# A change to a kernel

A Trainium2 kernel in raw Bass. Each change is traced through the code before it is run; then its result is given, and at the end why.

## The inputs

From the reference program:

~~~python
kernel_name = 'mk_dlrm_tower_d1_rec_r8_702ea5'
~~~

The reference program's inputs, by name, type and shape:

~~~text
r_dense_x: float32 [2048, 128]
ids: int32 [2048, 26]
tbl_0: float32 [1250, 128]
tbl_1: float32 [12500, 128]
tbl_2: float32 [1250, 128]
tbl_3: float32 [125000, 128]
tbl_4: float32 [1250, 128]
tbl_5: float32 [1250, 128]
tbl_6: float32 [1000, 128]
tbl_7: float32 [1000, 128]
tbl_8: float32 [12500, 128]
tbl_9: float32 [1000, 128]
tbl_10: float32 [1000, 128]
tbl_11: float32 [1000, 128]
tbl_12: float32 [1000, 128]
tbl_13: float32 [1250, 128]
tbl_14: float32 [12500, 128]
tbl_15: float32 [1000, 128]
tbl_16: float32 [1000, 128]
tbl_17: float32 [12500, 128]
tbl_18: float32 [12500, 128]
tbl_19: float32 [1000, 128]
tbl_20: float32 [12500, 128]
tbl_21: float32 [1250, 128]
tbl_22: float32 [1000, 128]
tbl_23: float32 [1250, 128]
tbl_24: float32 [1250, 128]
tbl_25: float32 [12500, 128]
W_top1: float32 [479, 512]
b_top1: float32 [512]
W_top2: float32 [512, 256]
b_top2: float32 [256]
W_top3: float32 [256, 1]
~~~

## The kernel

This version passes the check below.

~~~python
from contextlib import ExitStack
import concourse.bass as bass
from concourse import mybir
F32 = mybir.dt.float32
I32 = mybir.dt.int32
ALU = mybir.AluOpType
ACT = mybir.ActivationFunctionType
B, D, F = 2048, 128, 26
NF = F + 1
H1, H2 = 512, 256
P = 128
SLOT = 32
TILE = P
PAIR = 2 * TILE
STEPS = B // PAIR
S4 = P // SLOT
GROUPS = TILE // S4
QF = 4
QUADS = (NF + QF - 1) // QF
JB = 7
JS = S4 * JB
SETG = 8
SETS = GROUPS // SETG
BANKG = 4
N1, N2 = H1 // P, H2 // P
EVEN = {0: 0, 1: 4, 2: 7}
def quads_before(u, parity):
    return (QUADS * u + 1 - parity) // 2
def tower_kernel(nc, x, ids, tables, w1_pairs, w1_dense, w2, w3, b1, b2, out):
    ctx = ExitStack()
    with ctx:
        sb = lambda name, shape, dt=F32: ctx.enter_context(nc.sbuf_tensor(name, shape, dt))
        ps = lambda name, shape: ctx.enter_context(nc.psum_tensor(name, shape, F32))
        sem = lambda name: ctx.enter_context(nc.semaphore(name))
        ident = sb("ident", [P, P])
        w1z_sb = sb("w1z_sb", [P, JB, H1])
        w1x_sb = sb("w1x_sb", [P, H1])
        w2_sb = sb("w2_sb", [P, N1, H2])
        w3_sb = sb("w3_sb", [P, N2])
        b1_sb = sb("b1_sb", [P, N1])
        b2_sb = sb("b2_sb", [P, N2])
        idx = [sb(f"idx{u}", [P, F], I32) for u in range(2)]
        rows = [sb(f"rows{u}", [P, NF, D]) for u in range(2)]
        emb = [sb(f"emb{u}", [P, TILE, SLOT]) for u in range(2)]
        xT = sb("xT", [P, 2, S4, GROUPS])
        gram = [sb(f"gram{u}", [P, JS, GROUPS]) for u in range(2)]
        z = sb("z", [P, 2 * S4, JB, GROUPS])
        h1 = sb("h1", [P, N1, PAIR])
        h2 = sb("h2", [P, N2, PAIR])
        y_sb = sb("y_sb", [1, B])
        ps_t = [ps(f"ps_t{i}", [P, QF, TILE]) for i in range(2)]
        ps_g = [ps(f"ps_g{i}", [P, 2, 512]) for i in range(2)]
        ps_m = [ps(f"ps_m{i}", [P, 2, PAIR]) for i in range(2)]
        ident_made = sem("ident_made")
        weights_in = sem("weights_in")
        slots_zeroed = sem("slots_zeroed")
        room_seen = sem("room_seen")
        idx_in = [sem(f"idx_in{u}") for u in range(2)]
        x_in = [sem(f"x_in{u}") for u in range(2)]
        rows_in = [[sem(f"rows_in{u}_{k}") for k in range(QUADS)] for u in range(2)]
        quad_transposed = sem("quad_transposed")
        quad_moved = [sem("even_quad_moved"), sem("odd_quad_moved")]
        set_done = sem("set_done")
        set_moved = [sem("set_moved_dve"), sem("set_moved_act")]
        gram_spread = [sem(f"gram_spread{u}") for u in range(2)]
        w1_done = sem("w1_done")
        h1_made = sem("h1_made")
        w2_done = sem("w2_done")
        h2_made = sem("h2_made")
        w3_done = sem("w3_done")
        y_made = sem("y_made")
        y_out = sem("y_out")
        block = ctx.enter_context(nc.Block())
        x_t = x.rearrange("(t p) d -> t p d", p=TILE)
        ids_t = ids.rearrange("(t p) f -> t p f", p=TILE)
        out_row = out.rearrange("b o -> o b")
        quad_fields = [list(range(k * QF, min(NF, (k + 1) * QF))) for k in range(QUADS)]
        SPREADS = 16 * S4 * S4
        @block.gpsimd
        def _(pool):
            nc.gpsimd.memset(ident[:], 0.0).then_inc(ident_made, 1)
            pool.wait_ge(ident_made, 1)
            nc.gpsimd.affine_select(out=ident[:], in_=ident[:], compare_op=ALU.not_equal, fill=1.0, base=0,
                                    pattern=[[-1, P]], channel_multiplier=1).then_inc(ident_made, 1)
            def gather(t, first):
                for u in range(2):
                    pool.wait_ge(idx_in[u], 16 * t + 16)
                    for k in range(QUADS):
                        if not first:
                            pool.wait_ge(quad_transposed, 2 * QUADS * t - 2 * QUADS + QUADS * u + k + 1)
                            pool.sem_inc(room_seen, 1)
                        for f in quad_fields[k]:
                            if f < F:
                                pool.indirect_dma_start(
                                    out=rows[u][:, f, :], out_offset=None, in_=tables[f],
                                    in_offset=bass.IndirectOffsetOnAxis(ap=idx[u][:, f:f + 1], axis=0),
                                ).then_inc(rows_in[u][k], 16)
            gather(0, True)
            with pool.Fori(1, STEPS) as t:
                gather(t, False)
        @block.sync
        def _(sp):
            def load(t, u, first):
                if not first:
                    last = 16 * sum(f < F for f in quad_fields[-1])
                    sp.wait_ge(rows_in[u][QUADS - 1], last * t)
                sp.dma_start(idx[u][:], ids_t[2 * t + u]).then_inc(idx_in[u], 16)
                if not first:
                    sp.wait_ge(quad_transposed, 2 * QUADS * t - QUADS * (1 - u))
                sp.dma_start(rows[u][:, F, :], x_t[2 * t + u]).then_inc(x_in[u], 16)
            def spread(t, u, first):
                if not first and u == 0:
                    sp.wait_ge(w1_done, 2 * t)
                for e in range(2):
                    sp.wait_ge(set_moved[e], 2 * SETS * t + SETS * (u + 1))
                for s in range(S4):
                    for q in range(S4):
                        sp.dma_start(z[SLOT * q:SLOT * (q + 1), S4 * u + s, :, :],
                                     gram[u][SLOT * s:SLOT * (s + 1), JB * q:JB * (q + 1), :]
                                     ).then_inc(gram_spread[u], 16)
            def step(t, first, last):
                for u in range(2):
                    if not last:
                        load(t + 1, u, False)
                    spread(t, u, first)
            load(0, 0, True)
            load(0, 1, True)
            step(0, True, False)
            with sp.Fori(1, STEPS - 1) as t:
                step(t, False, False)
            step(STEPS - 1, False, True)
            sp.wait_ge(y_made, STEPS + 1)
            sp.dma_start(out_row, y_sb[:]).then_inc(y_out, 16)
            sp.wait_ge(y_out, 16)
        def move_quad(eng_wait, copy, t, u, k, first):
            m = QUADS * u + k
            eng_wait(quad_transposed, 2 * QUADS * t + m + 1)
            if k < 2:
                if not first:
                    eng_wait(set_done, 2 * SETS * t - 2 * SETS + SETS * (u + 1))
            n = len(quad_fields[k])
            dst = emb[u][:, :, k * QF:k * QF + n].rearrange("p b f -> p f b")
            if k == QUADS - 1:
                copy(xT[:, u], ps_t[m % 2][:, n - 1, :].rearrange("p (g s) -> p s g", s=S4))
            copy(dst, ps_t[m % 2][:, 0:n, :]).then_inc(quad_moved[m % 2], 1)
        def move_sets(eng_wait, copy, t, u, members, e, first):
            for c in range(SETS):
                eng_wait(set_done, 2 * SETS * t + SETS * u + c + 1)
                if c == 0 and not first:
                    eng_wait(gram_spread[u], SPREADS * t)
                for s in members:
                    for b in range(2):
                        src = ps_g[c % 2][SLOT * s:SLOT * (s + 1), b, 0:BANKG * S4 * NF].rearrange(
                            "p (g s j) -> p s j g", s=S4, j=NF)[:, s]
                        g0 = SETG * c + BANKG * b
                        last = copy(gram[u][SLOT * s:SLOT * (s + 1), 0:NF, g0:g0 + BANKG], src)
                last.then_inc(set_moved[e], 1)
        @block.vector
        def _(dve):
            nc.vector.memset(y_sb[:], 0.0).then_inc(y_made, 1)
            for u in range(2):
                nc.vector.memset(emb[u][:, :, NF:SLOT], 0.0)
                nc.vector.memset(gram[u][:, NF:JS, :], 0.0).then_inc(slots_zeroed, 1)
            def step(t, first):
                for u in range(2):
                    for k in range(QUADS):
                        if (QUADS * u + k) % 2 == 0:
                            move_quad(dve.wait_ge, nc.vector.tensor_copy, t, u, k, first)
                    move_sets(dve.wait_ge, nc.vector.tensor_copy, t, u, (0, 1), 0, first)
                    if u == 0 and not first:
                        finish(t - 1)
            def finish(t):
                dve.wait_ge(w3_done, t + 1)
                nc.vector.tensor_copy(y_sb[:, bass.ts(t, PAIR)].rearrange("o (u g s) -> o u s g", u=2, s=S4),
                                      ps_m[1][0:1, 0, :].rearrange("o (u s g) -> o u s g", u=2, s=S4)).then_inc(y_made, 1)
            step(0, True)
            with dve.Fori(1, STEPS) as t:
                step(t, False)
            finish(STEPS - 1)
        @block.scalar
        def _(act):
            for dst, src in ((b1_sb[:], b1), (b2_sb[:], b2), (w3_sb[:], w3), (w1z_sb[:], w1_pairs), (w1x_sb[:], w1_dense),
                             (w2_sb[:], w2)):
                act.dma_start(dst, src).then_inc(weights_in, 16)
            def layers(t):
                for n in range(N1):
                    act.wait_ge(w1_done, 2 * t + n // 2 + 1)
                    nc.scalar.activation(h1[:, n, :], ps_m[n // 2][:, n % 2, :], ACT.Relu,
                                         bias=b1_sb[:, n:n + 1]).then_inc(h1_made, 1)
            def layer2(t):
                act.wait_ge(w2_done, t + 1)
                for n in range(N2):
                    nc.scalar.activation(h2[:, n, :], ps_m[0][:, n, :], ACT.Relu,
                                         bias=b2_sb[:, n:n + 1]).then_inc(h2_made, 1)
            def step(t, first):
                for u in range(2):
                    for k in range(QUADS):
                        if u == 0 and k == QUADS - 1 and not first:
                            layers(t - 1)
                        if (QUADS * u + k) % 2 == 1:
                            move_quad(act.wait_ge, nc.scalar.copy, t, u, k, first)
                    move_sets(act.wait_ge, nc.scalar.copy, t, u, (2, 3), 1, first)
                    if u == 0 and not first:
                        layer2(t - 1)
            step(0, True)
            act.wait_ge(weights_in, 96)
            with act.Fori(1, STEPS) as t:
                step(t, False)
            layers(STEPS - 1)
            layer2(STEPS - 1)
        @block.tensor
        def _(pe):
            def transposes(t, u, k, first):
                m = QUADS * u + k
                if m >= 2 or not first:
                    pe.wait_ge(quad_moved[m % 2], QUADS * t + m // 2)
                pe.wait_ge(rows_in[u][k], 16 * sum(f < F for f in quad_fields[k]) * (t + 1))
                if k == QUADS - 1:
                    pe.wait_ge(x_in[u], 16 * t + 16)
                for i, f in enumerate(quad_fields[k]):
                    last = nc.tensor.transpose(ps_t[m % 2][:, i, :], rows[u][:, f, :], ident[:])
                last.then_inc(quad_transposed, 1)
            def products(t, u, first):
                for e in range(2):
                    pe.wait_ge(quad_moved[e], QUADS * t + quads_before(u + 1, e))
                for c in range(SETS):
                    if c >= 2 or u == 1 or not first:
                        for e in range(2):
                            pe.wait_ge(set_moved[e], 2 * SETS * t + SETS * u + c - 1)
                    for i in range(SETG):
                        g = SETG * c + i
                        o = (i % BANKG) * S4 * NF
                        last = nc.tensor.matmul(ps_g[c % 2][:, i // BANKG, o:o + S4 * NF],
                                                emb[u][:, S4 * g:S4 * (g + 1), :].rearrange("p s f -> p (s f)"),
                                                emb[u][:, S4 * g:S4 * (g + 1), 0:NF], start=True, stop=True)
                    last.then_inc(set_done, 1)
            def layer1(t):
                for u in range(2):
                    pe.wait_ge(gram_spread[u], SPREADS * t + SPREADS)
                for n in range(N1):
                    if n == N1 // 2:
                        pe.wait_ge(y_made, t + 1)
                    to, cols = ps_m[n // 2][:, n % 2, :], slice(P * n, P * (n + 1))
                    for jj in range(JB):
                        nc.tensor.matmul(to, w1z_sb[:, jj, cols], z[:, :, jj, :], start=jj == 0, stop=False)
                    last = nc.tensor.matmul(to, w1x_sb[:, cols], xT[:].rearrange("p u s g -> p (u s g)"), start=False, stop=True)
                    if n % 2:
                        last.then_inc(w1_done, 1)
            def layer2(t):
                for n in range(N2):
                    for c in range(N1):
                        if n == 0:
                            pe.wait_ge(h1_made, N1 * t + N1)
                        last = nc.tensor.matmul(ps_m[0][:, n, :], w2_sb[:, c, P * n:P * (n + 1)], h1[:, c, :],
                                                start=c == 0, stop=c == N1 - 1)
                last.then_inc(w2_done, 1)
            def layer3(t):
                pe.wait_ge(h2_made, N2 * t + N2)
                for n in range(N2):
                    last = nc.tensor.matmul(ps_m[1][0:1, 0, :], w3_sb[:, n:n + 1], h2[:, n, :], start=n == 0, stop=n == N2 - 1)
                last.then_inc(w3_done, 1)
            def step(t, first):
                for u in range(2):
                    for k in range(QUADS):
                        if u == 0 and k == QUADS - 1 and not first:
                            layer1(t - 1)
                        transposes(t, u, k, first)
                    products(t, u, first)
                    if u == 0 and not first:
                        layer2(t - 1)
                        layer3(t - 1)
            pe.wait_ge(ident_made, 2)
            pe.wait_ge(slots_zeroed, 2)
            pe.wait_ge(weights_in, 96)
            step(0, True)
            with pe.Fori(1, STEPS) as t:
                step(t, False)
            layer1(STEPS - 1)
            layer2(STEPS - 1)
            layer3(STEPS - 1)
def kernel(**inputs):
    import numpy as np
    import concourse.bacc as bacc
    from concourse.bass_utils import run_bass_kernel_spmd
    arrays = {name: np.ascontiguousarray(a) for name, a in inputs.items()}
    w1 = arrays.pop("W_top1")
    pairs = NF * (NF - 1) // 2
    i, j = np.triu_indices(NF, k=1)
    laid = np.zeros((S4, SLOT, JB, H1), w1.dtype)
    laid[j // JB, i, j % JB] = w1[:pairs]
    arrays["w1_pairs"] = laid.reshape(P, JB, H1)
    arrays["w1_dense"] = np.ascontiguousarray(w1[pairs:])
    arrays["w2"] = np.ascontiguousarray(arrays.pop("W_top2").reshape(N1, P, H2).transpose(1, 0, 2))
    arrays["w3"] = np.ascontiguousarray(arrays.pop("W_top3").reshape(N2, P).T)
    arrays["b1"] = np.ascontiguousarray(arrays.pop("b_top1").reshape(N1, P).T)
    arrays["b2"] = np.ascontiguousarray(arrays.pop("b_top2").reshape(N2, P).T)
    nc = bacc.Bacc("TRN2", target_bir_lowering=False, num_devices=1)
    ap = {name: nc.dram_tensor(name, a.shape, mybir.dt.from_np(a.dtype), kind="ExternalInput").ap()
          for name, a in arrays.items()}
    out = nc.dram_tensor("y", (B, 1), F32, kind="ExternalOutput").ap()
    tower_kernel(nc, ap["r_dense_x"], ap["ids"], [ap[f"tbl_{f}"] for f in range(F)], ap["w1_pairs"], ap["w1_dense"],
                 ap["w2"], ap["w3"], ap["b1"], ap["b2"], out)
    return run_bass_kernel_spmd(nc, [arrays], core_ids=[0]).results[0]["y"]
~~~

## The check

Each version is built for the chip and then run in the instruction-level simulator with its race detector on. The run must end, and the outputs must be finite and agree with the reference within bounds. A version can fail by a data race, a semaphore race, a deadlock, NaN or inf, wrong values, a read of memory that it has not written, or a refusal by the build. The simulator fills memory that was never written with NaN and refuses most reads of bytes that still belong to an earlier tile.

## Change 1, to the kernel above

~~~diff
--- before.py
+++ after.py
@@ -2,6 +2,7 @@
 import concourse.bass as bass
 from concourse import mybir
 F32 = mybir.dt.float32
+F32R = mybir.dt.float32r
 I32 = mybir.dt.int32
 ALU = mybir.AluOpType
 ACT = mybir.ActivationFunctionType
@@ -15,73 +16,138 @@
 STEPS = B // PAIR
 S4 = P // SLOT
 GROUPS = TILE // S4
-QF = 4
-QUADS = (NF + QF - 1) // QF
 JB = 7
 JS = S4 * JB
-SETG = 8
+GW = 256
+SETG = 4
 SETS = GROUPS // SETG
-BANKG = 4
 N1, N2 = H1 // P, H2 // P
-EVEN = {0: 0, 1: 4, 2: 7}
-def quads_before(u, parity):
-    return (QUADS * u + 1 - parity) // 2
-def tower_kernel(nc, x, ids, tables, w1_pairs, w1_dense, w2, w3, b1, b2, out):
+OH_FIELDS = (6, 7, 9, 10, 11, 12, 15)
+OH_ROWS = 1000
+KT = 8
+OH_P = OH_ROWS // KT
+KH = KT // 2
+NOH = len(OH_FIELDS)
+HALVES = 2 * NOH
+ITEMS = [list(range(i, min(NOH, i + 2))) for i in range(0, NOH, 2)]
+NI = len(ITEMS)
+GATHERED = tuple(f for f in range(F) if f not in OH_FIELDS)
+NG = len(GATHERED)
+XS = NG
+OS = NG + 1
+SLOT_OF = GATHERED + (F,) + OH_FIELDS
+QF = 4
+QUADS = (NG + 1) // QF
+assert QUADS * QF == NG + 1 and NI % 2 == 0
+def tower_kernel(nc, x, ids, ids_oh, gathered, oh_tables, w1_pairs, w1_dense, w2, w3, b1, b2, out):
     ctx = ExitStack()
     with ctx:
         sb = lambda name, shape, dt=F32: ctx.enter_context(nc.sbuf_tensor(name, shape, dt))
         ps = lambda name, shape: ctx.enter_context(nc.psum_tensor(name, shape, F32))
         sem = lambda name: ctx.enter_context(nc.semaphore(name))
         ident = sb("ident", [P, P])
-        w1z_sb = sb("w1z_sb", [P, JB, H1])
-        w1x_sb = sb("w1x_sb", [P, H1])
-        w2_sb = sb("w2_sb", [P, N1, H2])
+        row_of = sb("row_of", [P, KT], I32)
+        tab = sb("tab", [P, NOH, 2, KT, D], F32R)
+        w1_sb = sb("w1_sb", [P, 2, JB + 1, H1], F32R)
+        w2_sb = sb("w2_sb", [P, 2, N1, H2], F32R)
         w3_sb = sb("w3_sb", [P, N2])
         b1_sb = sb("b1_sb", [P, N1])
         b2_sb = sb("b2_sb", [P, N2])
         idx = [sb(f"idx{u}", [P, F], I32) for u in range(2)]
-        rows = [sb(f"rows{u}", [P, NF, D]) for u in range(2)]
-        emb = [sb(f"emb{u}", [P, TILE, SLOT]) for u in range(2)]
-        xT = sb("xT", [P, 2, S4, GROUPS])
+        rows = [sb(f"rows{u}", [P, NG + 1, D]) for u in range(2)]
+        ids_b = sb("ids_b", [P, NOH, PAIR], I32)
+        onehot = [sb(f"onehot{r}", [P, KH, PAIR], F32R) for r in range(2)]
+        emb = sb("emb", [P, GROUPS, 2, S4, SLOT], F32R)
+        emb_oh = sb("emb_oh", [P, NOH, TILE])
+        xz = sb("xz", [P, 2, 2, S4, GROUPS], F32R)
         gram = [sb(f"gram{u}", [P, JS, GROUPS]) for u in range(2)]
-        z = sb("z", [P, 2 * S4, JB, GROUPS])
+        zh = sb("zh", [P, 2 * S4, JB, GROUPS], F32R)
+        zl = sb("zl", [P, 2 * S4, JB, GROUPS], F32R)
         h1 = sb("h1", [P, N1, PAIR])
+        h1h = sb("h1h", [P, N1, PAIR], F32R)
+        h1l = sb("h1l", [P, N1, PAIR], F32R)
         h2 = sb("h2", [P, N2, PAIR])
-        y_sb = sb("y_sb", [1, B])
+        y_sb = sb("y_sb", [P, 2 * STEPS])
+        y_rows = sb("y_rows", [2 * STEPS, TILE])
         ps_t = [ps(f"ps_t{i}", [P, QF, TILE]) for i in range(2)]
-        ps_g = [ps(f"ps_g{i}", [P, 2, 512]) for i in range(2)]
+        ps_g = [ps(f"ps_g{i}", [P, SETG, GW]) for i in range(2)]
         ps_m = [ps(f"ps_m{i}", [P, 2, PAIR]) for i in range(2)]
-        ident_made = sem("ident_made")
-        weights_in = sem("weights_in")
-        slots_zeroed = sem("slots_zeroed")
+        consts_made = sem("consts_made")
+        small_in = sem("small_in")
+        chunk_in = [sem(f"chunk_in{r}") for r in range(4)]
+        chunk_h = sem("chunk_h")
+        chunk_l = sem("chunk_l")
+        pads_zeroed = sem("pads_zeroed")
         room_seen = sem("room_seen")
         idx_in = [sem(f"idx_in{u}") for u in range(2)]
+        ids_in = sem("ids_in")
         x_in = [sem(f"x_in{u}") for u in range(2)]
         rows_in = [[sem(f"rows_in{u}_{k}") for k in range(QUADS)] for u in range(2)]
+        onehot_made = sem("onehot_made")
+        onehot_used = sem("onehot_used")
+        item_h = sem("item_h")
+        item_l = sem("item_l")
+        held_h = sem("held_h")
+        held_l = sem("held_l")
         quad_transposed = sem("quad_transposed")
-        quad_moved = [sem("even_quad_moved"), sem("odd_quad_moved")]
+        quad_h = sem("quad_h")
+        quad_l = sem("quad_l")
+        x_kept = sem("x_kept")
         set_done = sem("set_done")
-        set_moved = [sem("set_moved_dve"), sem("set_moved_act")]
+        set_h = sem("set_h")
+        set_moved = sem("set_moved")
         gram_spread = [sem(f"gram_spread{u}") for u in range(2)]
+        z_h = sem("z_h")
+        z_l = sem("z_l")
         w1_done = sem("w1_done")
-        h1_made = sem("h1_made")
+        h1_h = sem("h1_h")
+        h1_l = sem("h1_l")
         w2_done = sem("w2_done")
         h2_made = sem("h2_made")
         w3_done = sem("w3_done")
         y_made = sem("y_made")
+        y_turned = sem("y_turned")
         y_out = sem("y_out")
         block = ctx.enter_context(nc.Block())
+        f32 = lambda ap: ap.bitcast(F32)
         x_t = x.rearrange("(t p) d -> t p d", p=TILE)
         ids_t = ids.rearrange("(t p) f -> t p f", p=TILE)
-        out_row = out.rearrange("b o -> o b")
-        quad_fields = [list(range(k * QF, min(NF, (k + 1) * QF))) for k in range(QUADS)]
+        quad_slots = [range(k * QF, (k + 1) * QF) for k in range(QUADS)]
         SPREADS = 16 * S4 * S4
+        ROWS_IN = [16 * sum(v < NG for v in quad_slots[k]) for k in range(QUADS)]
+        ORDER = [w for k in range(max(NI, QUADS)) for w in
+                 ([("item", k)] if k < NI else []) + ([("quad", k)] if k < QUADS else [])]
+        item_fills = [2 * ITEMS[i][-1] + 2 for i in range(NI)]
+        chunks = []
+        for n in range(NOH):
+            rows_of = oh_tables[n].rearrange("(p k) d -> p k d", k=KT)
+            for a in range(2):
+                ks = slice(KH * a, KH * (a + 1))
+                chunks.append((rows_of[:, ks, :], OH_P, tab[0:OH_P, n, 0, ks, :], tab[0:OH_P, n, 1, ks, :]))
+        TAB_CHUNKS = len(chunks)
+        for jj in range(JB + 1):
+            src = w1_pairs[:, jj, :] if jj < JB else w1_dense
+            chunks.append((src, P, w1_sb[:, 0, jj, :], w1_sb[:, 1, jj, :]))
+        for a in range(2):
+            cs = slice(a * N1 // 2, (a + 1) * N1 // 2)
+            chunks.append((w2[:, cs, :], P, w2_sb[:, 0, cs, :], w2_sb[:, 1, cs, :]))
+        flat = [t[:].rearrange("p a b -> p (a b)") for t in (h1, gram[0], gram[1])]
+        stages = [flat[0][:, 0:512], flat[0][:, 512:1024], flat[1][:, 0:512], flat[2][:, 0:512]]
+        def staged(c):
+            src, parts, hi, _ = chunks[c]
+            at = stages[c % 4][0:parts, :]
+            return at if len(hi.shape) == 2 else at.rearrange("p (a b) -> p a b", a=hi.shape[1])
+        def by_vector(part, slots):
+            return emb[:, :, part, :, slots.start:slots.stop].rearrange("p g s f -> p f g s")
+        def grouped(ap):
+            return ap.rearrange("p f (g s) -> p f g s", s=S4)
         @block.gpsimd
         def _(pool):
-            nc.gpsimd.memset(ident[:], 0.0).then_inc(ident_made, 1)
-            pool.wait_ge(ident_made, 1)
+            nc.gpsimd.memset(ident[:], 0.0).then_inc(consts_made, 1)
+            pool.wait_ge(consts_made, 1)
             nc.gpsimd.affine_select(out=ident[:], in_=ident[:], compare_op=ALU.not_equal, fill=1.0, base=0,
-                                    pattern=[[-1, P]], channel_multiplier=1).then_inc(ident_made, 1)
+                                    pattern=[[-1, P]], channel_multiplier=1).then_inc(consts_made, 1)
+            nc.gpsimd.iota(row_of[:], pattern=[[1, KT]], base=0, channel_multiplier=KT).then_inc(consts_made, 1)
             def gather(t, first):
                 for u in range(2):
                     pool.wait_ge(idx_in[u], 16 * t + 16)
@@ -89,10 +155,11 @@
                         if not first:
                             pool.wait_ge(quad_transposed, 2 * QUADS * t - 2 * QUADS + QUADS * u + k + 1)
                             pool.sem_inc(room_seen, 1)
-                        for f in quad_fields[k]:
-                            if f < F:
+                        for v in quad_slots[k]:
+                            if v < NG:
+                                f = GATHERED[v]
                                 pool.indirect_dma_start(
-                                    out=rows[u][:, f, :], out_offset=None, in_=tables[f],
+                                    out=rows[u][:, v, :], out_offset=None, in_=gathered[v],
                                     in_offset=bass.IndirectOffsetOnAxis(ap=idx[u][:, f:f + 1], axis=0),
                                 ).then_inc(rows_in[u][k], 16)
             gather(0, True)
@@ -102,192 +169,319 @@
         def _(sp):
             def load(t, u, first):
                 if not first:
-                    last = 16 * sum(f < F for f in quad_fields[-1])
-                    sp.wait_ge(rows_in[u][QUADS - 1], last * t)
+                    sp.wait_ge(rows_in[u][QUADS - 1], ROWS_IN[-1] * t)
                 sp.dma_start(idx[u][:], ids_t[2 * t + u]).then_inc(idx_in[u], 16)
                 if not first:
                     sp.wait_ge(quad_transposed, 2 * QUADS * t - QUADS * (1 - u))
-                sp.dma_start(rows[u][:, F, :], x_t[2 * t + u]).then_inc(x_in[u], 16)
+                sp.dma_start(rows[u][:, XS, :], x_t[2 * t + u]).then_inc(x_in[u], 16)
+            def load_ids(t, first):
+                if not first:
+                    sp.wait_ge(onehot_made, HALVES * t)
+                sp.dma_start(ids_b[:], ids_oh[:, bass.ts(t, PAIR)].partition_broadcast(P)).then_inc(ids_in, 16)
             def spread(t, u, first):
                 if not first and u == 0:
-                    sp.wait_ge(w1_done, 2 * t)
-                for e in range(2):
-                    sp.wait_ge(set_moved[e], 2 * SETS * t + SETS * (u + 1))
+                    sp.wait_ge(w1_done, N1 * t)
+                sp.wait_ge(set_moved, 2 * SETS * t + SETS * (u + 1))
                 for s in range(S4):
                     for q in range(S4):
-                        sp.dma_start(z[SLOT * q:SLOT * (q + 1), S4 * u + s, :, :],
-                                     gram[u][SLOT * s:SLOT * (s + 1), JB * q:JB * (q + 1), :]
-                                     ).then_inc(gram_spread[u], 16)
+                        sp.dma_start(f32(zl[SLOT * q:SLOT * (q + 1), S4 * u + s, :, :]),
+                                     gram[u][SLOT * s:SLOT * (s + 1), JB * q:JB * (q + 1), :]).then_inc(gram_spread[u], 16)
             def step(t, first, last):
-                for u in range(2):
-                    if not last:
-                        load(t + 1, u, False)
-                    spread(t, u, first)
+                if not last:
+                    load(t + 1, 0, False)
+                    load_ids(t + 1, False)
+                spread(t, 0, first)
+                if not last:
+                    load(t + 1, 1, False)
+                spread(t, 1, first)
             load(0, 0, True)
             load(0, 1, True)
+            load_ids(0, True)
+            for c, (src, _, _, _) in enumerate(chunks):
+                if c >= 4:
+                    sp.wait_ge(chunk_l, c - 3)
+                sp.dma_start(staged(c), src).then_inc(chunk_in[c % 4], 16)
             step(0, True, False)
             with sp.Fori(1, STEPS - 1) as t:
                 step(t, False, False)
             step(STEPS - 1, False, True)
             sp.wait_ge(y_made, STEPS + 1)
-            sp.dma_start(out_row, y_sb[:]).then_inc(y_out, 16)
+            sp.dma_start(out.rearrange("(t p) o -> t (p o)", p=TILE), y_rows[:]).then_inc(y_out, 16)
             sp.wait_ge(y_out, 16)
-        def move_quad(eng_wait, copy, t, u, k, first):
-            m = QUADS * u + k
-            eng_wait(quad_transposed, 2 * QUADS * t + m + 1)
-            if k < 2:
-                if not first:
-                    eng_wait(set_done, 2 * SETS * t - 2 * SETS + SETS * (u + 1))
-            n = len(quad_fields[k])
-            dst = emb[u][:, :, k * QF:k * QF + n].rearrange("p b f -> p f b")
-            if k == QUADS - 1:
-                copy(xT[:, u], ps_t[m % 2][:, n - 1, :].rearrange("p (g s) -> p s g", s=S4))
-            copy(dst, ps_t[m % 2][:, 0:n, :]).then_inc(quad_moved[m % 2], 1)
-        def move_sets(eng_wait, copy, t, u, members, e, first):
-            for c in range(SETS):
-                eng_wait(set_done, 2 * SETS * t + SETS * u + c + 1)
-                if c == 0 and not first:
-                    eng_wait(gram_spread[u], SPREADS * t)
-                for s in members:
-                    for b in range(2):
-                        src = ps_g[c % 2][SLOT * s:SLOT * (s + 1), b, 0:BANKG * S4 * NF].rearrange(
-                            "p (g s j) -> p s j g", s=S4, j=NF)[:, s]
-                        g0 = SETG * c + BANKG * b
-                        last = copy(gram[u][SLOT * s:SLOT * (s + 1), 0:NF, g0:g0 + BANKG], src)
-                last.then_inc(set_moved[e], 1)
+        @block.scalar
+        def _(act):
+            for dst, src in ((b1_sb, b1), (b2_sb, b2), (w3_sb, w3)):
+                act.dma_start(dst[:], src).then_inc(small_in, 16)
+            for c, (_, _, hi, _) in enumerate(chunks):
+                act.wait_ge(chunk_in[c % 4], 16 * (c // 4 + 1))
+                nc.scalar.copy(hi, staged(c)).then_inc(chunk_h, 1)
+            act.wait_ge(chunk_l, len(chunks))
+            act.wait_ge(small_in, 48)
+            def item(t, i):
+                act.wait_ge(onehot_used, HALVES * t + item_fills[i])
+                a, n = ITEMS[i][0], len(ITEMS[i])
+                nc.scalar.copy(emb_oh[:, a:a + n, :], ps_m[i % 2][:, 0:n, TILE:PAIR])
+                nc.scalar.copy(by_vector(0, slice(OS + a, OS + a + n)),
+                               grouped(ps_m[i % 2][:, 0:n, 0:TILE])).then_inc(item_h, 1)
+            def quad(t, u, k):
+                m = QUADS * u + k
+                act.wait_ge(quad_transposed, 2 * QUADS * t + m + 1)
+                nc.scalar.copy(by_vector(0, slice(QF * k, QF * (k + 1))), grouped(ps_t[m % 2][:])).then_inc(quad_h, 1)
+            def move_sets(t, u, first):
+                for c in range(SETS):
+                    act.wait_ge(set_done, 2 * SETS * t + SETS * u + c + 1)
+                    if c == 0 and not first:
+                        act.wait_ge(gram_spread[u], SPREADS * t)
+                    for s in range(S4):
+                        ss = slice(SLOT * s, SLOT * (s + 1))
+                        last = nc.scalar.activation(
+                            gram[u][ss, 0:NF, SETG * c:SETG * (c + 1)].rearrange("p j g -> p g j"),
+                            ps_g[c % 2][ss, :, JS * s:JS * s + NF], ACT.Copy, scale=0.5)
+                    last.then_inc(set_h, 1)
+            def split_z(t, u):
+                act.wait_ge(gram_spread[u], SPREADS * t + SPREADS)
+                us = slice(S4 * u, S4 * (u + 1))
+                nc.scalar.copy(zh[:, us], f32(zl[:, us])).then_inc(z_h, 1)
+            def layer1(t):
+                for n in range(N1):
+                    act.wait_ge(w1_done, N1 * t + n + 1)
+                    for to in (h1, h1h):
+                        last = nc.scalar.activation(to[:, n, :], ps_m[n // 2][:, n % 2, :], ACT.Relu,
+                                                    bias=b1_sb[:, n:n + 1])
+                    last.then_inc(h1_h, 1)
+            def layer2(t):
+                act.wait_ge(w2_done, t + 1)
+                for n in range(N2):
+                    last = nc.scalar.activation(h2[:, n, :], ps_m[0][:, n, :], ACT.Relu, bias=b2_sb[:, n:n + 1])
+                last.then_inc(h2_made, 1)
+            def step(t, first):
+                if not first:
+                    act.wait_ge(set_done, 2 * SETS * t)
+                    act.wait_ge(x_kept, 2 * t)
+                    act.wait_ge(held_l, t)
+                for what, k in ORDER:
+                    item(t, k) if what == "item" else quad(t, 0, k)
+                if not first:
+                    split_z(t - 1, 1)
+                    layer1(t - 1)
+                move_sets(t, 0, first)
+                if not first:
+                    layer2(t - 1)
+                act.wait_ge(x_kept, 2 * t + 1)
+                nc.scalar.copy(by_vector(0, slice(OS, NF)), grouped(emb_oh[:])).then_inc(held_h, 1)
+                for k in range(QUADS):
+                    quad(t, 1, k)
+                move_sets(t, 1, first)
+                split_z(t, 0)
+            step(0, True)
+            with act.Fori(1, STEPS) as t:
+                step(t, False)
+            split_z(STEPS - 1, 1)
+            layer1(STEPS - 1)
+            layer2(STEPS - 1)
         @block.vector
         def _(dve):
-            nc.vector.memset(y_sb[:], 0.0).then_inc(y_made, 1)
+            nc.vector.memset(f32(emb[:, :, :, :, NF:SLOT].rearrange("p g h s f -> p (g h s) f")), 0.0)
+            for c, (_, _, hi, lo) in enumerate(chunks):
+                dve.wait_ge(chunk_h, c + 1)
+                nc.vector.tensor_tensor(lo, staged(c), f32(hi), ALU.subtract).then_inc(chunk_l, 1)
             for u in range(2):
-                nc.vector.memset(emb[u][:, :, NF:SLOT], 0.0)
-                nc.vector.memset(gram[u][:, NF:JS, :], 0.0).then_inc(slots_zeroed, 1)
+                nc.vector.memset(gram[u][:, NF:JS, :], 0.0).then_inc(pads_zeroed, 1)
+            dve.wait_ge(consts_made, 3)
+            def fill(t, h, first):
+                n, a = h // 2, h % 2
+                if h == 0:
+                    dve.wait_ge(ids_in, 16 * t + 16)
+                if h >= 2 or not first:
+                    dve.wait_ge(onehot_used, HALVES * t + h - 1)
+                for k in range(KH):
+                    last = nc.vector.tensor_scalar(onehot[h % 2][0:OH_P, k, :], ids_b[0:OH_P, n, :],
+                                                   row_of[0:OH_P, KH * a + k:KH * a + k + 1], None, ALU.is_equal)
+                last.then_inc(onehot_made, 1)
+            def item(t, i):
+                dve.wait_ge(item_h, NI * t + i + 1)
+                a, n = ITEMS[i][0], len(ITEMS[i])
+                slots = slice(OS + a, OS + a + n)
+                nc.vector.tensor_tensor(by_vector(1, slots), grouped(ps_m[i % 2][:, 0:n, 0:TILE]),
+                                        f32(by_vector(0, slots)), ALU.subtract).then_inc(item_l, 1)
+            def quad(t, u, k):
+                m = QUADS * u + k
+                slots = slice(QF * k, QF * (k + 1))
+                dve.wait_ge(quad_h, 2 * QUADS * t + m + 1)
+                nc.vector.tensor_tensor(by_vector(1, slots), grouped(ps_t[m % 2][:]), f32(by_vector(0, slots)),
+                                        ALU.subtract).then_inc(quad_l, 1)
+            def keep_x(t, u, first):
+                dve.wait_ge(quad_l, 2 * QUADS * t + QUADS * (u + 1))
+                if u == 0 and not first:
+                    dve.wait_ge(w1_done, N1 * t)
+                nc.vector.tensor_copy(xz[:, :, u].rearrange("p h s g -> p g h s"),
+                                      f32(emb[:, :, :, :, XS])).then_inc(x_kept, 1)
+            def move_sets(t, u):
+                for c in range(SETS):
+                    dve.wait_ge(set_h, 2 * SETS * t + SETS * u + c + 1)
+                    for s in range(S4):
+                        ss = slice(SLOT * s, SLOT * (s + 1))
+                        to = gram[u][ss, 0:NF, SETG * c:SETG * (c + 1)].rearrange("p j g -> p g j")
+                        last = nc.vector.tensor_tensor(to, ps_g[c % 2][ss, :, JS * (S4 + s):JS * (S4 + s) + NF], to, ALU.add)
+                    last.then_inc(set_moved, 1)
+            def split_z(t, u):
+                dve.wait_ge(z_h, 2 * t + u + 1)
+                us = slice(S4 * u, S4 * (u + 1))
+                nc.vector.tensor_tensor(zl[:, us], f32(zl[:, us]), f32(zh[:, us]), ALU.subtract).then_inc(z_l, 1)
+            def layer1(t):
+                for n in range(N1):
+                    dve.wait_ge(h1_h, N1 * t + n + 1)
+                    nc.vector.tensor_tensor(h1l[:, n, :], h1[:, n, :], f32(h1h[:, n, :]), ALU.subtract).then_inc(h1_l, 1)
+            def keep_y(t):
+                dve.wait_ge(w3_done, t + 1)
+                nc.vector.tensor_copy(y_sb[:, bass.ts(t, 2)], ps_m[1][:, 0, 0:2]).then_inc(y_made, 1)
             def step(t, first):
-                for u in range(2):
-                    for k in range(QUADS):
-                        if (QUADS * u + k) % 2 == 0:
-                            move_quad(dve.wait_ge, nc.vector.tensor_copy, t, u, k, first)
-                    move_sets(dve.wait_ge, nc.vector.tensor_copy, t, u, (0, 1), 0, first)
-                    if u == 0 and not first:
-                        finish(t - 1)
-            def finish(t):
-                dve.wait_ge(w3_done, t + 1)
-                nc.vector.tensor_copy(y_sb[:, bass.ts(t, PAIR)].rearrange("o (u g s) -> o u s g", u=2, s=S4),
-                                      ps_m[1][0:1, 0, :].rearrange("o (u s g) -> o u s g", u=2, s=S4)).then_inc(y_made, 1)
+                filled = 0
+                for what, k in ORDER:
+                    if what == "item":
+                        until = min(HALVES, item_fills[k] + 2)
+                        for h in range(filled, until):
+                            fill(t, h, first)
+                        filled = until
+                        item(t, k)
+                    else:
+                        quad(t, 0, k)
+                if not first:
+                    split_z(t - 1, 1)
+                    layer1(t - 1)
+                keep_x(t, 0, first)
+                move_sets(t, 0)
+                dve.wait_ge(held_h, t + 1)
+                nc.vector.tensor_tensor(by_vector(1, slice(OS, NF)), grouped(emb_oh[:]),
+                                        f32(by_vector(0, slice(OS, NF))), ALU.subtract).then_inc(held_l, 1)
+                for k in range(QUADS):
+                    quad(t, 1, k)
+                keep_x(t, 1, first)
+                if not first:
+                    keep_y(t - 1)
+                move_sets(t, 1)
+                split_z(t, 0)
             step(0, True)
             with dve.Fori(1, STEPS) as t:
                 step(t, False)
-            finish(STEPS - 1)
-        @block.scalar
-        def _(act):
-            for dst, src in ((b1_sb[:], b1), (b2_sb[:], b2), (w3_sb[:], w3), (w1z_sb[:], w1_pairs), (w1x_sb[:], w1_dense),
-                             (w2_sb[:], w2)):
-                act.dma_start(dst, src).then_inc(weights_in, 16)
-            def layers(t):
-                for n in range(N1):
-                    act.wait_ge(w1_done, 2 * t + n // 2 + 1)
-                    nc.scalar.activation(h1[:, n, :], ps_m[n // 2][:, n % 2, :], ACT.Relu,
-                                         bias=b1_sb[:, n:n + 1]).then_inc(h1_made, 1)
-            def layer2(t):
-                act.wait_ge(w2_done, t + 1)
-                for n in range(N2):
-                    nc.scalar.activation(h2[:, n, :], ps_m[0][:, n, :], ACT.Relu,
-                                         bias=b2_sb[:, n:n + 1]).then_inc(h2_made, 1)
-            def step(t, first):
-                for u in range(2):
-                    for k in range(QUADS):
-                        if u == 0 and k == QUADS - 1 and not first:
-                            layers(t - 1)
-                        if (QUADS * u + k) % 2 == 1:
-                            move_quad(act.wait_ge, nc.scalar.copy, t, u, k, first)
-                    move_sets(act.wait_ge, nc.scalar.copy, t, u, (2, 3), 1, first)
-                    if u == 0 and not first:
-                        layer2(t - 1)
-            step(0, True)
-            act.wait_ge(weights_in, 96)
-            with act.Fori(1, STEPS) as t:
-                step(t, False)
-            layers(STEPS - 1)
-            layer2(STEPS - 1)
+            split_z(STEPS - 1, 1)
+            layer1(STEPS - 1)
+            keep_y(STEPS - 1)
+            dve.wait_ge(y_turned, 1)
+            nc.vector.tensor_copy(y_rows[:].rearrange("t (g s) -> t s g", s=S4),
+                                  ps_t[0][0:2 * STEPS, 0, :].rearrange("t (s g) -> t s g", s=S4)).then_inc(y_made, 1)
         @block.tensor
         def _(pe):
-            def transposes(t, u, k, first):
+            def item(t, i, first):
+                if i >= 2:
+                    pe.wait_ge(item_l, NI * t + i - 1)
+                for n, tb in enumerate(ITEMS[i]):
+                    for a in range(2):
+                        h = 2 * tb + a
+                        pe.wait_ge(onehot_made, HALVES * t + h + 1)
+                        for k in range(KH):
+                            for part in range(2):
+                                last = nc.tensor.matmul(ps_m[i % 2][:, n, :], tab[0:OH_P, tb, part, KH * a + k, :],
+                                                        onehot[h % 2][0:OH_P, k, :],
+                                                        start=(a, k, part) == (0, 0, 0), stop=(a, k, part) == (1, KH - 1, 1))
+                        last.then_inc(onehot_used, 1)
+            def quad(t, u, k, first):
                 m = QUADS * u + k
                 if m >= 2 or not first:
-                    pe.wait_ge(quad_moved[m % 2], QUADS * t + m // 2)
-                pe.wait_ge(rows_in[u][k], 16 * sum(f < F for f in quad_fields[k]) * (t + 1))
-                if k == QUADS - 1:
+                    pe.wait_ge(quad_l, 2 * QUADS * t + m - 1)
+                pe.wait_ge(rows_in[u][k], ROWS_IN[k] * t + ROWS_IN[k])
+                if XS in quad_slots[k]:
                     pe.wait_ge(x_in[u], 16 * t + 16)
-                for i, f in enumerate(quad_fields[k]):
-                    last = nc.tensor.transpose(ps_t[m % 2][:, i, :], rows[u][:, f, :], ident[:])
+                for i, v in enumerate(quad_slots[k]):
+                    last = nc.tensor.transpose(ps_t[m % 2][:, i, :], rows[u][:, v, :], ident[:])
                 last.then_inc(quad_transposed, 1)
             def products(t, u, first):
-                for e in range(2):
-                    pe.wait_ge(quad_moved[e], QUADS * t + quads_before(u + 1, e))
+                pe.wait_ge(quad_l, 2 * QUADS * t + QUADS * (u + 1))
+                if u == 0:
+                    pe.wait_ge(item_l, NI * t + NI)
+                else:
+                    pe.wait_ge(held_l, t + 1)
                 for c in range(SETS):
                     if c >= 2 or u == 1 or not first:
-                        for e in range(2):
-                            pe.wait_ge(set_moved[e], 2 * SETS * t + SETS * u + c - 1)
+                        pe.wait_ge(set_moved, 2 * SETS * t + SETS * u + c - 1)
                     for i in range(SETG):
                         g = SETG * c + i
-                        o = (i % BANKG) * S4 * NF
-                        last = nc.tensor.matmul(ps_g[c % 2][:, i // BANKG, o:o + S4 * NF],
-                                                emb[u][:, S4 * g:S4 * (g + 1), :].rearrange("p s f -> p (s f)"),
-                                                emb[u][:, S4 * g:S4 * (g + 1), 0:NF], start=True, stop=True)
+                        last = nc.tensor.matmul(ps_g[c % 2][:, i, 0:2 * S4 * JS],
+                                                emb[:, g, 0].rearrange("p s f -> p (s f)"),
+                                                emb[:, g, :, :, 0:JS].rearrange("p h s f -> p (h s) f"),
+                                                start=True, stop=True)
                     last.then_inc(set_done, 1)
+            def three(to, w, cols, blocks):
+                terms = [(w[:, wp, b, cols], v[vp]) for wp, vp in ((0, 0), (0, 1), (1, 0)) for b, v in enumerate(blocks)]
+                for n, (lhs, rhs) in enumerate(terms):
+                    last = nc.tensor.matmul(to, lhs, rhs, start=n == 0, stop=n == len(terms) - 1)
+                return last
             def layer1(t):
-                for u in range(2):
-                    pe.wait_ge(gram_spread[u], SPREADS * t + SPREADS)
+                pe.wait_ge(z_l, 2 * t + 2)
+                pe.wait_ge(x_kept, 2 * t + 2)
+                blocks = [(zh[:, :, jj, :], zl[:, :, jj, :]) for jj in range(JB)]
+                blocks.append([xz[:, h].rearrange("p u s g -> p (u s g)") for h in range(2)])
                 for n in range(N1):
-                    if n == N1 // 2:
-                        pe.wait_ge(y_made, t + 1)
-                    to, cols = ps_m[n // 2][:, n % 2, :], slice(P * n, P * (n + 1))
-                    for jj in range(JB):
-                        nc.tensor.matmul(to, w1z_sb[:, jj, cols], z[:, :, jj, :], start=jj == 0, stop=False)
-                    last = nc.tensor.matmul(to, w1x_sb[:, cols], xT[:].rearrange("p u s g -> p (u s g)"), start=False, stop=True)
-                    if n % 2:
-                        last.then_inc(w1_done, 1)
+                    three(ps_m[n // 2][:, n % 2, :], w1_sb, slice(P * n, P * (n + 1)), blocks).then_inc(w1_done, 1)
             def layer2(t):
+                pe.wait_ge(h1_l, N1 * t + N1)
                 for n in range(N2):
-                    for c in range(N1):
-                        if n == 0:
-                            pe.wait_ge(h1_made, N1 * t + N1)
-                        last = nc.tensor.matmul(ps_m[0][:, n, :], w2_sb[:, c, P * n:P * (n + 1)], h1[:, c, :],
-                                                start=c == 0, stop=c == N1 - 1)
+                    last = three(ps_m[0][:, n, :], w2_sb, slice(P * n, P * (n + 1)),
+                                 [(h1h[:, c, :], h1l[:, c, :]) for c in range(N1)])
                 last.then_inc(w2_done, 1)
             def layer3(t):
-                pe.wait_ge(h2_made, N2 * t + N2)
-                for n in range(N2):
-                    last = nc.tensor.matmul(ps_m[1][0:1, 0, :], w3_sb[:, n:n + 1], h2[:, n, :], start=n == 0, stop=n == N2 - 1)
+                pe.wait_ge(h2_made, t + 1)
+                for u in range(2):
+                    for n in range(N2):
+                        last = nc.tensor.matmul(ps_m[1][:, 0, u:u + 1], h2[:, n, TILE * u:TILE * (u + 1)],
+                                                w3_sb[:, n:n + 1], start=n == 0, stop=n == N2 - 1)
                 last.then_inc(w3_done, 1)
             def step(t, first):
-                for u in range(2):
-                    for k in range(QUADS):
-                        if u == 0 and k == QUADS - 1 and not first:
-                            layer1(t - 1)
-                        transposes(t, u, k, first)
-                    products(t, u, first)
-                    if u == 0 and not first:
-                        layer2(t - 1)
-                        layer3(t - 1)
-            pe.wait_ge(ident_made, 2)
-            pe.wait_ge(slots_zeroed, 2)
-            pe.wait_ge(weights_in, 96)
+                for what, k in ORDER:
+                    if what == "item":
+                        if k == 1 and not first:
+                            pe.wait_ge(quad_l, 2 * QUADS * t)
+                        item(t, k, first)
+                    else:
+                        quad(t, 0, k, first)
+                if not first:
+                    pe.wait_ge(item_l, NI * t + NI)
+                    layer1(t - 1)
+                products(t, 0, first)
+                if not first:
+                    layer2(t - 1)
+                for k in range(QUADS):
+                    quad(t, 1, k, first)
+                if not first:
+                    layer3(t - 1)
+                products(t, 1, first)
+            pe.wait_ge(consts_made, 3)
+            pe.wait_ge(pads_zeroed, 2)
+            pe.wait_ge(small_in, 48)
+            pe.wait_ge(chunk_l, len(chunks))
             step(0, True)
             with pe.Fori(1, STEPS) as t:
                 step(t, False)
             layer1(STEPS - 1)
             layer2(STEPS - 1)
             layer3(STEPS - 1)
+            pe.wait_ge(y_made, STEPS)
+            nc.tensor.transpose(ps_t[0][0:2 * STEPS, 0, :], y_sb[:], ident[:]).then_inc(y_turned, 1)
 def kernel(**inputs):
     import numpy as np
     import concourse.bacc as bacc
     from concourse.bass_utils import run_bass_kernel_spmd
     arrays = {name: np.ascontiguousarray(a) for name, a in inputs.items()}
+    arrays["ids_oh"] = np.ascontiguousarray(arrays["ids"][:, list(OH_FIELDS)].T)
     w1 = arrays.pop("W_top1")
     pairs = NF * (NF - 1) // 2
-    i, j = np.triu_indices(NF, k=1)
+    row = np.zeros((NF, NF), np.int64)
+    a, b = np.triu_indices(NF, k=1)
+    row[a, b] = row[b, a] = np.arange(pairs)
+    i, j = np.nonzero(~np.eye(NF, dtype=bool))
+    vec = np.array(SLOT_OF)
     laid = np.zeros((S4, SLOT, JB, H1), w1.dtype)
-    laid[j // JB, i, j % JB] = w1[:pairs]
+    laid[j // JB, i, j % JB] = w1[row[vec[i], vec[j]]]
     arrays["w1_pairs"] = laid.reshape(P, JB, H1)
     arrays["w1_dense"] = np.ascontiguousarray(w1[pairs:])
     arrays["w2"] = np.ascontiguousarray(arrays.pop("W_top2").reshape(N1, P, H2).transpose(1, 0, 2))
@@ -298,6 +492,7 @@
     ap = {name: nc.dram_tensor(name, a.shape, mybir.dt.from_np(a.dtype), kind="ExternalInput").ap()
           for name, a in arrays.items()}
     out = nc.dram_tensor("y", (B, 1), F32, kind="ExternalOutput").ap()
-    tower_kernel(nc, ap["r_dense_x"], ap["ids"], [ap[f"tbl_{f}"] for f in range(F)], ap["w1_pairs"], ap["w1_dense"],
+    tower_kernel(nc, ap["r_dense_x"], ap["ids"], ap["ids_oh"], [ap[f"tbl_{f}"] for f in GATHERED],
+                 [ap[f"tbl_{f}"] for f in OH_FIELDS], ap["w1_pairs"], ap["w1_dense"],
                  ap["w2"], ap["w3"], ap["b1"], ap["b2"], out)
     return run_bass_kernel_spmd(nc, [arrays], core_ids=[0]).results[0]["y"]
~~~

### Trace

1. Inventory in diff order.
   - Constants: SETG 4, SETS 8, GW 256, one-hot fields (NOH 7, HALVES 14, NI 4), NG 19, QUADS 5.
   - SBUF: adds `tab`, split weights, `ids_b`, `onehot`, single `emb` with hi/lo parts, `emb_oh`, `xz`, `zh`/`zl`, `h1h`/`h1l`, `y_rows`.
   - PSUM: `ps_g` becomes [P,4,256]; `ps_t` and `ps_m` keep their shapes.
   - Semaphores: chunk, item, held, quad_h/l, x_kept, set_h/moved, z_h/l, h1_h/l, y_turned.
   - Pool: adds `iota` and gathers only 19 tables. SP: adds `load_ids`, chunk loads, and a spread into `zl`.
   - ACT makes high parts, DVE low parts and one-hots. PE gets items, 224-column products, three-term layers and a final transpose.
   - Host: `ids_oh` and a two-sided `w1_pairs`.

2. Space in bytes per partition: ident 512, row_of 32, tab 57344, w1 32768, w2 8192, w3/b1/b2 32, idx 208, rows 20480, ids_b 7168, onehot 8192, emb 32768, emb_oh 3584, xz 2048, gram 7168, zh+zl 14336, three h1 12288, h2 2048, y_sb 64, y_rows 512. The sum is 209744. The limit is about 208 KiB, so about 3,000 bytes remain. PSUM: 2·2048 + 2·4096 + 2·2048 = 16384, exactly eight banks. Each `ps_m[i]` is one whole bank holding two 1024-byte halves.

3. Chunks: 14 + 8 + 2 = 24. Chunk 0 goes to stage 0; ACT waits `chunk_in[0]`≥16. Chunk 4 reuses the stage after `chunk_l`≥1, which is DVE's read of chunk 0. Chunk 23 waits for 20 and its ACT copy waits for 96. Only one DMA is in flight per `chunk_in`, so no increments mix. Stages cover gram columns 0..511, while the pad memset touches 864..895, after the last subtract. ACT holds gram and h1 writes behind `chunk_l`≥24.

4. One-hot meaning: `row_of[p,k]` = 8p+k, and the table is viewed "(p k) d" with k=8, so partition and slot agree; 125·8 = 1000. Only 0:125 of tab and onehot is written, and only that is read. The VectorE notes allow an int32 pointer scalar, and the ids stay below 2^24.

5. Can the fills deadlock? DVE fills halves 0..5 before item 0; fill 5 needs `onehot_used`≥4, which PE item 0 supplies. Fill 9 needs 8: PE item 1 has no `item_l` wait, and quad 0 only needs earlier quads and its gathered rows (`rows_in`). Fill 13 needs 12: PE item 2 waits `item_l`≥1, already given. The last item consumes 14. For step t the bases are 14t on both sides, so the counts close.

6. Is `ps_m[1]` free at item 1 of step t? The wait there is `quad_l`≥10t, and DVE runs `keep_y(t-2)` after those quads, so this wait alone is too weak. However, PE's `products(t-1,1)` at c=2 waited for the first `set_moved` of u=1, and DVE's `move_sets(t-1,1)` follows `keep_y`. DVE is a strict FIFO, so the read is over. For `ps_m[0]`, PE's layer3 waited for `h2_made` after ACT's reads.

7. Is `emb` reused too early? ACT starts step t with `set_done`≥16t, `x_kept`≥2t and `held_l`≥t. Between halves it passes all eight `set_done` of u=0 and then `x_kept`≥2t+1. PE's u=1 products wait `quad_l` and `held_l`. Nothing is left open here. Pads 27..31 are memset before `pads_zeroed`, and PE waits for 2.

8. Arithmetic of gram: stationary hi, moving hi and lo, giving 0.5·hh + h_i·l_j. The host lays the weight at both (i,j) and (j,i); their sum is hh + hl + lh. Column 27 and rows 27..31 give zero. Spread block q takes columns 7q..7q+6, matching `laid[j // JB, i, j % JB]`. Values agree.

9. PSUM banks for sets: `ps_g[c % 2]` is written by four matmuls of 224 columns, two per bank, none crossing. `set_done` comes after all four, then ACT reads, then DVE after `set_h`, then PE reuses it two sets later on `set_moved`. Within `ps_t`, PE, ACT and DVE are chained the same way. Items: ACT waits `item_fills[i]` (4, 8, 12, 14), so both tables in the bank are finished before its read.

10. Layer 1 is where the handshake changed. Before, `if n % 2: last.then_inc(w1_done, 1)` signalled only when both halves of a bank were written, and ACT waited `2 * t + n // 2 + 1`. Now PE runs
    `three(ps_m[n // 2][:, n % 2, :], w1_sb, ...).then_inc(w1_done, 1)`
    for every n, and ACT runs `act.wait_ge(w1_done, N1 * t + n + 1)` and then two activations reading `ps_m[n // 2][:, n % 2, :]`. Does something hold PE between n=0 and n=1? Its waits, `z_l` and `x_kept`, stand before the loop. Batch step 0, which runs in step 1: `w1_done` becomes 1, ACT reads `ps_m[0]` bytes 0..1023 on all partitions, and PE at once issues 24 matmuls of 256 columns into bytes 1024..2047 of the same bank, same quadrants. n=2/n=3 on `ps_m[1]` repeat it, and so does every later step, including the tail `layer1(STEPS - 1)`.

11. Do disjoint columns excuse this? The Trainium skill's PSUM page says they do not: a TensorE write and a ScalarE read in one bank and quadrant at once raise PSUM_COLLISION even at disjoint columns, and guards must be by bank × quadrant. ACT's path to that read at n=0 has only `split_z(t-1,1)` before it, whose `z_h` PE's `z_l` already depends on, so ACT is ready and waiting. Overlap is practically unavoidable. The bytes themselves are not shared, so a byte-only check would see nothing.

12. Remaining places. Layer 2 signals once after both halves. Layer 3 writes columns 0 and 1 of `ps_m[1]` and signals once; the u=1 start clears bits of a finished sum. `xz` reuse waits `w1_done`≥4t; spread waits the same before `zl`. Tail: eight `keep_y` give `y_made`=8, the final copy gives 9, and SP waits 9. `ps_t[0]` is free by then. Whether the builder objects to pads written through an F32 view of F32R is not settled by the Trainium skill.

13. Weighing: space, counts, values and reuse close. The one fault found is step 10, an unordered ACT read and PE write in one PSUM bank, met in the first layer 1. The forecast is a bank conflict; the remaining doubt is whether it is judged by bank or by bytes.

Verdict before the run: it fails with a data race (chance of passing: 22 in 100).

### Result

The version failed with a data race.

~~~text
PsumBankConflict: PSUM bank conflict (core 0): Activation READ(ps_m0) and the earlier PE WRITE(ps_m0) both use PSUM bank 6, partitions 0-31, and nothing orders them: the earlier instruction is PE instruction #390 and engine Activation is only synchronized with PE instructions through #372.
Prior Instruction I-2122 :  PE Matmult out=[dt.float32@ps_m0_set+256:[[512, 128], [1, 256]]] in=[dt.float32r@zh_set+32:[[1792, 128], [224, 8], [1, 32]], dt.float32r@w1_sb_set+4736:[[8192, 128], [1, 128]]] start_tensor_calc=False stop_tensor_calc=False tile_size=(128, 128) tile_position=(0, 0) 
Current Instruction I-808 : ACT Activation wait:S[w1_done]>=R[Activation_tmp_805] out=[dt.float32@h1_set:[[1024, 128], [1, 256]]] in=[dt.float32@ps_m0_set:[[512, 128], [1, 256]], dt.float32@b1_sb_set:[[4, 128], [1, 1]], 1, 0] func=ActivationFunctionType.Relu 
~~~

## Trying a fix

Step 10 found this fault. The Activation that reads `ps_m0` columns 0..255 waits on `w1_done`; the unordered Matmult, PE #390, writes columns 256..511 of the same bank 6, while ACT is synchronized with PE only through #372. ACT's wait must cover both halves of each bank.

~~~diff
--- before.py
+++ after.py
@@ -245,5 +245,5 @@
             def layer1(t):
                 for n in range(N1):
-                    act.wait_ge(w1_done, N1 * t + n + 1)
+                    act.wait_ge(w1_done, N1 * t + 2 * (n // 2) + 2)
                     for to in (h1, h1h):
                         last = nc.scalar.activation(to[:, n, :], ps_m[n // 2][:, n % 2, :], ACT.Relu,
~~~

ACT now waits for 4t+2 before `ps_m[0]` and 4t+4 before `ps_m[1]`, so both halves of a bank are complete before either is read. PE still gives four increments per batch step, so the waits of SP and DVE stand, and PE needs nothing from ACT inside the loop, so no deadlock arises. Space is unchanged. Layer 2, layer 3 and item reuse of both banks already follow the readers. A later fault hidden by this first stop remains the main risk. Chance of passing: 87 in 100.

The patched version passed the check.

The run confirms the patch and the forecast; the patched version was not run on a chip. It cures the fault: ACT reads a bank of layer 1 only after both halves are written. What it gives up is ACT's Relu of one half during PE's work on the other half, which is the conflict itself. Overlap across the two banks stays. The items, layer 2 and layer 3 already wait for finished banks, and no other place to mend was found.

## Why change 1 failed

The rule that decides the case is on the Trainium skill's PSUM page: accesses of two engines to one bank × quadrant need an order, even at disjoint columns. Before the change, `if n % 2:` gave one count per finished bank, and ACT waited for `2 * t + n // 2 + 1`. A chip would be harmed, by that page: `PSUM_COLLISION`, status 1004, and mostly wrong data in colliding reads.

The trace in hindsight. The forecast of change 1 was right. Steps 10 and 11 decided it, and they hold. The result settles the doubt of step 13, "whether it is judged by bank or by bytes": by bank. It also closes the open point of step 12, the pads "written through an F32 view of F32R": the build accepted them, and the patched version passes with them. No second fault was named.

To carry over. When a change moves a semaphore increment from once per PSUM bank to once per slice, check whether the producer's next slice lies in the same bank and quadrant that the released reader is reading. Disjoint columns do not make that safe.
